# A change to a kernel

A Trainium2 kernel in raw Bass. Each change is traced through the code before it is run; then its result is given, and at the end why.

## The inputs

From the reference program:

~~~python
kernel_name = 'mk_seq_postln_d1_jaxref_r8_88af9b'
_drawn_inputs = setup_inputs
def setup_inputs(seed: int=0):
    np.random.seed(seed)
    _w = jnp.asarray
    def _L0_attn_setup():
        import jax, jax.numpy as jnp
        import numpy as np
        N_HEADS = 16
        MODEL_DIM = 128
        INPUT_DIM = 128
        HEAD_DIM = MODEL_DIM // N_HEADS
        key = jax.random.key(seed)
        k_x, k_wq, k_bq, k_wo, k_bo = jax.random.split(key, 5)
        B, S = (2, 256)
        x = jax.random.normal(k_x, (B, S, INPUT_DIM), dtype=jnp.float32)
        lim1 = 1.0 / np.sqrt(INPUT_DIM)
        w_qkv = jax.random.uniform(k_wq, (INPUT_DIM, 3 * MODEL_DIM), minval=-lim1, maxval=lim1, dtype=jnp.float32)
        b_qkv = jax.random.uniform(k_bq, (3 * MODEL_DIM,), minval=-lim1, maxval=lim1, dtype=jnp.float32)
        lim2 = 1.0 / np.sqrt(MODEL_DIM)
        w_out = jax.random.uniform(k_wo, (MODEL_DIM, MODEL_DIM), minval=-lim2, maxval=lim2, dtype=jnp.float32)
        b_out = jax.random.uniform(k_bo, (MODEL_DIM,), minval=-lim2, maxval=lim2, dtype=jnp.float32)
        return {'x': x, 'w_qkv': w_qkv, 'b_qkv': b_qkv, 'w_out': w_out, 'b_out': b_out}
    _L0_attn_in = _L0_attn_setup()
    def _L0_ffn_setup():
        import jax, jax.numpy as jnp
        import numpy as np
        D_MODEL, FF_DIM = (128, 256)
        N_SHARED, N_ROUTED, TOP_K = (1, 8, 2)
        BATCH, SEQ = (2, 256)
        key = jax.random.key(seed)
        ks = jax.random.split(key, 8)
        init = lambda k, shape: jax.random.normal(k, shape, jnp.float32) * 0.02
        x = jax.random.normal(ks[0], (BATCH, SEQ, D_MODEL), jnp.float32)
        Wg = init(ks[1], (D_MODEL, N_ROUTED))
        Ws1 = init(ks[2], (D_MODEL, FF_DIM))
        Ws3 = init(ks[3], (D_MODEL, FF_DIM))
        Ws2 = init(ks[4], (FF_DIM, D_MODEL))
        We1 = init(ks[5], (N_ROUTED, D_MODEL, FF_DIM))
        We3 = init(ks[6], (N_ROUTED, D_MODEL, FF_DIM))
        We2 = init(ks[7], (N_ROUTED, FF_DIM, D_MODEL))
        return {'x': x, 'Wg': Wg, 'Ws1': Ws1, 'Ws3': Ws3, 'Ws2': Ws2, 'We1': We1, 'We3': We3, 'We2': We2}
    _L0_ffn_in = _L0_ffn_setup()
    _d = {'L0_attn_x': _L0_attn_in['x'], 'L0_attn_w_qkv': _L0_attn_in['w_qkv'], 'L0_attn_b_qkv': _L0_attn_in['b_qkv'], 'L0_attn_w_out': _L0_attn_in['w_out'], 'L0_attn_b_out': _L0_attn_in['b_out'], 'L0_ffn_Wg': _L0_ffn_in['Wg'], 'L0_ffn_Ws1': _L0_ffn_in['Ws1'], 'L0_ffn_Ws3': _L0_ffn_in['Ws3'], 'L0_ffn_Ws2': _L0_ffn_in['Ws2'], 'L0_ffn_We1': _L0_ffn_in['We1'], 'L0_ffn_We3': _L0_ffn_in['We3'], 'L0_ffn_We2': _L0_ffn_in['We2']}
    _x0 = _d['L0_attn_x']
    _d['L0_attn_x'] = jax.random.normal(jax.random.fold_in(jax.random.key(seed), 1), (8, 512, 128), dtype=_x0.dtype)
    del _x0
    return _d
def setup_inputs(seed=0):
    import zlib
    import numpy as np
    out = dict(_drawn_inputs(seed))
    spreads = {}
    factors = {'L0_attn_w_qkv': 3.569,
     'L0_attn_b_qkv': 6.055,
     'L0_attn_w_out': 3.353,
     'L0_ffn_Wg': 8.0,
     'L0_ffn_Ws1': 8.0,
     'L0_ffn_Ws3': 8.0,
     'L0_ffn_Ws2': 8.0,
     'L0_ffn_We1': 8.0,
     'L0_ffn_We3': 8.0,
     'L0_ffn_We2': 8.0}
    for name, (base, spread) in spreads.items():
        noise = np.random.default_rng([zlib.crc32(name.encode()), seed]).standard_normal(out[name].shape)
        drawn = base * np.exp(spread * noise) if base else spread * noise
        out[name] = jnp.asarray(drawn.astype(out[name].dtype))
    for name, factor in factors.items():
        out[name] = (out[name] * factor).astype(out[name].dtype)
    return out
~~~

## The kernel

This version passes the check below. Parts that the changes do not touch are left out, as marked.

~~~python
from collections import namedtuple
from contextlib import ExitStack
import concourse.bass as bass
from concourse import mybir
F32 = mybir.dt.float32
F32R = mybir.dt.float32r
BF16 = mybir.dt.bfloat16
I32 = mybir.dt.int32
ALU = mybir.AluOpType
ACT = mybir.ActivationFunctionType
AX = mybir.AxisListType
P = 128
EPS = 1e-5
TOP_K = 2
class Jobs:
# ... lines 16 to 28 left out
    def at(self, b, i, at):
        inner = not isinstance(b, int)
# ... lines 31 to 38 left out
        if at == 2 and (inner or 0 <= s - 2 < self.quads):
            kinds.append("valsT")
# ... lines 41 to 51 left out
        if not inner:
            own += [(kind, -1, ii) for kind, ii, stage, step in self.SOONER if (stage, step) == (s, at)]
        return own
    def number(self, kind, b, i):
        if isinstance(b, int):
            return self.index[kind, 4 * b + i]
        return b * self.period + (self.index[kind, 8 + i] - 2 * self.period)
def layer(nc, x, w_qkv, b_qkv, w_out, b_out, wg, ws1, ws3, ws2, we1, we3, we2, out):
    B, S, D = x.shape
# ... lines 61 to 64 left out
    QUADS = B * S // P
    TILES = QUADS
# ... lines 67 to 79 left out
    jobs = Jobs(B)
# ... lines 81 to 84 left out
    with ctx:
# ... lines 86 to 89 left out
        def sem(name):
            return ctx.enter_context(nc.semaphore(name))
# ... lines 92 to 125 left out
        prob = sb("prob", [P, 2, 4, NCH, 512])
        pv_sb = sb("pv_sb", [P, 512])
        rden = sb("rden", [P, NCH, 4])
        vals = sb("vals", [P, NCH, 4, 4, HD])
        valsT = sb("valsT", [P, 512])
        xres = sb("xres", [P, NCH, D])
        res = sb("res", [P, NCH, D])
        stats = sb("stats", [P, NCH, 6])
        mv = sb("mv", [P, NCH, 2])
        veps = sb("veps", [P, NCH])
        half = sb("half", [P, NCH])
        rstd = sb("rstd", [P, NCH])
        x1 = sb("x1", [P, NCH, D])
        x1T = valsT
        rows = sb("rows", [P, NCH, TOP_K, ROW])
        ids_i = sb("ids_i", [P, NCH, TOP_K], I32)
        ge = sb("ge", [P, NCH, E])
        g = sb("g", [P, NCH, E])
        g2 = sb("g2", [P, NCH, E])
        tmp = sb("tmp", [P, NCH, E])
        hot = sb("hot", [P, TOP_K, NCH, E])
        both = sb("both", [P, NCH, E])
        top = sb("top", [P, TOP_K, NCH])
        pick = sb("pick", [P, NCH])
        tot = sb("tot", [P, NCH])
        before = sb("before", [P, NCH, E])
        count = sb("count", [P, E, NCH])
        cum = sb("cum", [P, E, NCH])
        fits = sb("fits", [P, E, NCH])
        held = sb("held", [P, E])
        held2 = sb("held2", [P, E])
        room = sb("room", [P, E])
        shift = sb("shift", [P, E])
        shift2 = sb("shift2", [P, E])
        more = sb("more", [P, E])
        ends = sb("ends", [P, E])
        end = sb("end", [P, 1])
        pos = sb("pos", [P, NCH, E])
        sel = sb("sel", [P, TOP_K, NCH, E])
        slot = sb("slot", [P, TOP_K, NCH])
        slot_i = sb("slot_i", [P, TOP_K, NCH], I32)
        all_ends = sb("all_ends", [P, B, E])
        iota_i = sb("iota_i", [P, E], I32)
        iota_e = sb("iota_e", [P, E])
        limits = sb("limits", [P, NCH])
        after_tile0 = sb("after_tile0", [P, E, NCH])
        ones = sb("ones", [P, P])
        lower = sb("lower", [P, P])
        scoreA = psum("scoreA", [P, 2, 2, 512])
        scoreB = psum("scoreB", [P, 2, 512])
        pvp = psum("pvp", [P, 512])
        shared = psum("shared", [P, 512])
        w_loaded = sem("w_loaded")
        experts_loaded = sem("experts_loaded")
        qkv_loaded = sem("qkv_loaded")
        bias_loaded = sem("bias_loaded")
        setup = sem("setup")
        wk_done = sem("wk_done")
        cleared = sem("cleared")
        ones_set = sem("ones_set")
        blank_done = sem("blank_done")
        passed = sem("passed")
        x_loaded = [sem("x_loaded0"), sem("x_loaded1")]
        job_ready = sem("job_ready")
        job_read = sem("job_read")
        split_step = sem("split_step")
        split_done = sem("split_done")
        parts_stored = sem("parts_stored")
        stack_loaded = [sem("stack_loaded0"), sem("stack_loaded1")]
        a_ready = sem("a_ready")
        max_done = sem("max_done")
        msplit_step = sem("msplit_step")
        m_loaded = sem("m_loaded")
        maxima_turned = sem("maxima_turned")
        v_ready = sem("v_ready")
        b_ready = sem("b_ready")
# ... lines 202 to 207 stand in the diff
        stats_done = sem("stats_done")
        mv_done = sem("mv_done")
        veps_done = sem("veps_done")
        rstd_done = sem("rstd_done")
        x1_done = sem("x1_done")
        x1_stored = sem("x1_stored")
        rows_done = sem("rows_done")
        const_done = sem("const_done")
        route_step = sem("route_step")
        place_step = sem("place_step")
        slots_placed = sem("slots_placed")
        ids_done = sem("ids_done")
        scattered = sem("scattered")
        CLEARED = 16 * (SLOTS // 8)
        CONSTS = 11
        high_done = sem("high_done")
        low_done = sem("low_done")
        SPLITS = [(QUADS - 2, at) for at in (1, 3, 5, 7)] + [(QUADS - 1, at) for at in (1, 3, 5, 6, 7)]
        PLACE_STEPS = 40
        CHOICE_STEPS = 18
        ROUTE_STEPS = 44
        CHOSEN = 14
        PLACED = 38
        def routed_to(b):
            if isinstance(b, int):
                return CHOICE_STEPS * min(b, B - 2) + ROUTE_STEPS * max(b - (B - 2), 0)
            return CHOICE_STEPS * b
        def need(eng, s, value):
            if isinstance(value, int) and value <= 0:
                return
            eng.wait_ge(s, value)
            if not isinstance(value, int) and eng.engine in ALONE:
                eng.sem_inc(passed, 1)
        def has(b, i, ahead):
            return not isinstance(b, int) or 0 <= 4 * b + i + ahead < QUADS
        def finishing(b):
            return not isinstance(b, int) or 1 <= b <= B
        def routing(b):
            return not isinstance(b, int) or 2 <= b <= B
        def run_stages(eng, stage):
            for s in range(-4, 8):
                stage(s // 4, s % 4)
            with eng.Fori(2, B - 1) as b:
                for i in range(4):
                    stage(b, i)
            for s in range(QUADS - 4, QUADS + 1):
                stage(s // 4, s % 4)
        CHOSEN_AT = {(0, 1): (0, 1), (0, 3): (2, 3), (0, 5): (4,), (0, 7): (5,), (1, 1): (6,), (1, 3): (7,)}
        CHOSEN_AT_END = {(0, 1): (0, 1), (0, 3): (2, 3), (0, 5): (4, 5), (0, 7): (6, 7)}
        def choose(dve, b, at):
            def done(n):
                dve.wait_ge(route_step, routed_to(b) + n)
            def per_tile(ap):
                return ap[:, :, None].broadcast_to([P, NCH, E])
            experts = iota_e[:, None, :].broadcast_to([P, NCH, E])
            if at == 0:
                need(dve, slots_placed, min(b, B - 2) if isinstance(b, int) else b)
                dve.tensor_scalar(tmp[:], ge[:], 1.0, None, ALU.add).then_inc(route_step, 1)
                done(1)
                dve.reciprocal(g[:], tmp[:]).then_inc(route_step, 1)
                done(2)
            elif at == 1:
                dve.tensor_reduce(top[:, 0, :], g[:], AX.X, ALU.max).then_inc(route_step, 1)
                done(3)
                dve.tensor_tensor(tmp[:], g[:], per_tile(top[:, 0, :]), ALU.is_lt).then_inc(route_step, 1)
            elif at == 2:
                done(4)
                dve.scalar_tensor_tensor(tmp[:], tmp[:], float(E), experts, ALU.mult, ALU.add) \
                   .then_inc(route_step, 1)
                done(5)
                dve.tensor_reduce(pick[:], tmp[:], AX.X, ALU.min).then_inc(route_step, 1)
            elif at == 3:
                done(6)
                dve.tensor_tensor(hot[:, 0], experts, per_tile(pick[:]), ALU.is_equal).then_inc(route_step, 1)
                done(7)
                dve.scalar_tensor_tensor(g2[:], hot[:, 0], -2.0, g[:], ALU.mult, ALU.add).then_inc(route_step, 1)
# ... lines 284 to 308 left out
        def read_counts(dve, b, bank, read):
            dve.wait_ge(route_step, routed_to(b) + 17)
            if isinstance(b, int) and b >= B - 2:
# ... lines 312 to 319 left out
        def read_counts_job(dve, b):
            n = jobs.number("counts", b, 1)
            dve.wait_ge(job_ready, n + 1)
# ... lines 323 to 391 left out
        def place_rows(pool, b):
# ... lines 393 to 402 left out
            need(pool, job_read, jobs.number("counts", b + 2, 1) + 1)
# ... lines 404 to 443 left out
            done(23)
            pool.tensor_scalar(shift2[:], shift2[:], float(P), None, ALU.mult).then_inc(place_step, 1)
            done(24)
            op(shift2[:], shift2[:], room[:], ALU.subtract)
            done(25)
            op(shift2[:], shift2[:], shift[:], ALU.subtract)
            done(26)
            op(tmp[:], tmp[:], by_tile(shift2[:]), ALU.mult)
            done(27)
            op(pos[:], pos[:], tmp[:], ALU.add)
            done(28)
            op(sel[:], hot[:], pos[:, None].broadcast_to([P, TOP_K, NCH, E]), ALU.mult)
            done(29)
            op(sel[:, :, :, 0:4], sel[:, :, :, 0:4], sel[:, :, :, 4:8], ALU.add)
            done(30)
            op(sel[:, :, :, 0:2], sel[:, :, :, 0:2], sel[:, :, :, 2:4], ALU.add)
            done(31)
            op(slot[:], sel[:, :, :, 0], sel[:, :, :, 1], ALU.add)
            done(32)
            pool.tensor_copy(slot_i[:], slot[:]).then_inc(slots_placed, 1)
        def move_state(pool, b):
            def done(n):
                need(pool, place_step, PLACE_STEPS * b + n)
            used, added = fits[:, :, 0], fits[:, :, 2]
            pool.tensor_scalar(used, more[:], 0.0, None, ALU.is_gt).then_inc(place_step, 1)
            pool.tensor_scalar(added, more[:], float(P), None, ALU.mult).then_inc(place_step, 1)
            done(33)
            pool.tensor_tensor(shift2[:], shift2[:], used, ALU.mult).then_inc(place_step, 1)
            done(34)
            pool.tensor_tensor(room[:], room[:], added, ALU.add).then_inc(place_step, 1)
            done(35)
            pool.tensor_tensor(shift[:], shift[:], shift2[:], ALU.add).then_inc(place_step, 1)
            pool.tensor_copy(held[:], held2[:]).then_inc(place_step, 1)
            pool.tensor_copy(end[:], ends[:, E - 1:E]).then_inc(place_step, 1)
            pool.tensor_copy(all_ends[:, bass.ds(b, 1), :], ends[:, None, :]).then_inc(place_step, 1)
            done(PLACE_STEPS)
        def copy_rows(pool, b):
            need(pool, x1_done, b + 1)
            need(pool, scattered, CLEARED + 16 * NCH * TOP_K * b)
            for j in range(TOP_K):
                pool.tensor_copy(rows[:, :, j, 0:D], x1[:]).then_inc(rows_done, 1)
            need(pool, ids_done, b)
            pool.tensor_copy(rows[:, :, :, D].bitcast(I32), ids_i[:]).then_inc(rows_done, 1)
            need(pool, rows_done, 3 * (b + 1))
            pool.tensor_scalar(ids_i[:], ids_i[:], NCH * P * TOP_K, None, ALU.add).then_inc(ids_done, 1)
        def scatter_rows(pool, b, copies):
            if isinstance(b, int) and b >= B - 2:
                need(pool, route_step, routed_to(b) + PLACED)
            else:
                need(pool, slots_placed, b + 1)
            for n in copies:
                t, j = divmod(n, TOP_K)
                pool.indirect_dma_start(slots_dram, bass.IndirectOffsetOnAxis(ap=slot_i[:, j, t:t + 1], axis=0),
                                        rows[:, t, j, :], None).then_inc(scattered, 16)
        def count_rows(pe, bank):
            both_flat = both[:].rearrange("p t e -> p (t e)")
            pe.matmul(bank[:, 0:NCH * E], lower[:], both_flat, start=True, stop=True)
            return pe.matmul(bank[:, NCH * E:2 * NCH * E], ones[:], both_flat, start=True, stop=True)
        def pe_job(pe, kind, b, i):
            q = 4 * b + i
            need(pe, job_read, jobs.number(kind, b, i))
            if kind == "xT":
                pe.wait_ge(x_loaded[i % 2], 16 * (2 * b + 2 + i // 2 + 1))
                ins = pe.transpose(shared[:, 0:P], xin[:, i % 2, :], ident[:])
            elif kind == "qkv":
                if isinstance(b, int) and b < 0:
                    pe.wait_ge(setup, SETUP_STEPS)
                    pe.wait_ge(wk_done, 1)
                if has(b, i, 4):
                    pe.matmul(shared[:, 0:P], wq[:], xT[:, i, :], start=True, stop=True)
                    ins = pe.matmul(shared[:, P:2 * P], wk[:], xT[:, i, :], start=True, stop=True)
                if has(b, i, 1):
                    for h in range(4):
                        for low in range(4):
                            ins = pe.matmul(shared[32 * low:32 * low + 32, 2 * P + 32 * h:2 * P + 32 * h + 32],
                                            xT[:, (i + 1) % 4, 32 * h:32 * h + 32],
                                            wv[:].rearrange("p (q l) d -> p l q d", l=4)[:, low],
# ... lines 521 to 526 stand in the diff
                for c in range(NCH):
                    ins = pe.transpose(shared[:, c * P:(c + 1) * P],
                                       vals[:, c].rearrange("p g h d -> p (g h d)"), ident[:])
            elif kind == "proj":
                pe.wait_ge(w_loaded, 16 * 7)
                for c in range(NCH):
                    ins = pe.matmul(shared[:, c * P:(c + 1) * P], valsT[:, c * P:(c + 1) * P], w_o[:],
                                    start=True, stop=True)
            elif kind == "x1T":
                pe.wait_ge(x1_done, b)
                for c in range(NCH):
                    ins = pe.transpose(shared[:, c * P:(c + 1) * P], x1[:, c, :], ident[:])
            elif kind == "counts":
                pe.wait_ge(route_step, routed_to(b - 2) + CHOSEN)
                ins = count_rows(pe, shared)
            elif kind == "gate":
                for c in range(NCH):
                    ins = pe.matmul(shared[:, c * E:(c + 1) * E], x1T[:, c * P:(c + 1) * P], w_g[:],
                                    start=True, stop=True)
            ins.then_inc(job_ready, 1)
        def act_job(act, kind, b, i):
            q = 4 * b + i
            act.wait_ge(job_ready, jobs.number(kind, b, i) + 1)
            if kind == "xT":
                act.activation(xT[:, i, :], shared[:, 0:P], ACT.Copy).then_inc(job_read, 1)
            elif kind == "qkv":
                if has(b, i, 4):
                    need(act, split_done, q + 4)
                    if isinstance(b, int) and q == -4:
                        act.wait_ge(bias_loaded, 32)
                    for k in range(2):
                        last = act.activation(qk32[:, k].rearrange("p h t -> p (h t)"), shared[:, k * P:(k + 1) * P],
                                              ACT.Identity, bias=bq[:, k:k + 1])
                if has(b, i, 1):
                    need(act, v_ready, q + 1)
                    last = act.activation(v_raw[:].rearrange("p h c d -> p (h c d)"), shared[:, 2 * P:3 * P],
                                          ACT.Copy)
                last.then_inc(job_read, 1)
            elif kind == "oT":
                act.activation(valsT[:], shared[:], ACT.Copy).then_inc(job_read, 1)
            elif kind == "x1T":
                act.activation(x1T[:], shared[:], ACT.Copy).then_inc(job_read, 1)
            elif kind == "gate":
                need(act, route_step, routed_to(b - 2) + 1)
                act.activation(ge[:].rearrange("p t e -> p (t e)"), shared[:, 0:NCH * E], ACT.Exp,
                               scale=-1.0).then_inc(job_read, 1)
        def dve_job(dve, kind, b, i):
            q = 4 * b + i
            dve.wait_ge(job_ready, jobs.number(kind, b, i) + 1)
            if kind == "valsT":
                bank = shared[:].rearrange("p (q h c) -> p q h c", q=NCH, h=4)
                dve.wait_ge(job_read, jobs.number(kind, b, i))
                dve.reciprocal(rden[:], bank[:, :, :, HD]).then_inc(rden_done, 1)
                dve.wait_ge(rden_done, q - 1)
                if i == 2:
                    if not isinstance(b, int) or b >= 1:
                        dve.wait_ge(job_ready, jobs.number("oT", b, 1) + 1)
                dve.tensor_tensor(vals[:, :, (i - 2) % 4], bank[:, :, :, 0:HD],
                                  rden[:, :, :, None].broadcast_to([P, NCH, 4, HD]), ALU.mult) \
                    .then_inc(job_read, 1)
            elif kind == "proj":
                dve.wait_ge(xres_done, b)
                need(dve, x1_done, b - 1)
                dve.tensor_tensor(res[:], shared[:].rearrange("p (q d) -> p q d", d=D), xres[:], ALU.add) \
                   .then_inc(job_read, 1)
        def turn_maxima(dve, q, parity):
            maxima = mx[:, parity].rearrange("p h q -> p (h q)")
            dve.wait_ge(max_done, 8 * (q + 1))
            need(dve, maxima_turned, q)
            dve.tensor_scalar(m2[:, 0, :], maxima, -1.0, None, ALU.mult).then_inc(msplit_step, 1)
            need(dve, msplit_step, 2 * q + 1)
            dve.scalar_tensor_tensor(m2[:, 1, :], maxima, -1.0, m2[:, 0, :], ALU.mult, ALU.subtract) \
               .then_inc(msplit_step, 1)
            need(dve, msplit_step, 2 * q + 2)
            need(dve, m_loaded, 64 * q)
            dve.transpose(mT[:], m2[:].rearrange("p m x -> p (m x)")).then_inc(maxima_turned, 1)
        def statistics(dve, b, at):
            if at == 1:
                dve.wait_ge(job_read, jobs.number("proj", b, 2) + 1)
# ... lines 606 to 655 left out
        def x_high(act, b):
            act.wait_ge(xT_ready, b + 1)
            need(act, hT_ready, 4 * (b - 1))
            act.activation(ebT_high[:, b % 2, :], xT_bank, ACT.Copy).then_inc(xT_high_done, 1)
# ... lines 660 to 663 left out
        def attention_sync(sp):
            sp.dma_start(w_raw[:], w_qkv.rearrange("i (c k d) -> i c k d", k=3, d=HD)).then_inc(qkv_loaded, 16)
            def load_x(b, i):
                if has(b, i, 2):
                    bb, ii = (b, i - 2) if i > 1 else (b - 1, i + 2)
                    need(sp, job_ready, jobs.number("xT", bb, ii) + 1)
# ... lines 670 to 694 left out
            def stage(b, i):
                q = 4 * b + i
                if isinstance(b, int) and q == -3:
                    load_x(-1, 2)
                    load_x(-1, 3)
                if has(b, i, 4) and not (isinstance(b, int) and q < 0):
                    load_x(b, i)
                if has(b, i, 3):
# ... lines 703 to 712 left out
                ramp = isinstance(b, int) and q < 0
                if has(b, i, 1) and not ramp:
                    load_maxima()
                if has(b, i, 3):
                    need(sp, parts_stored, 16 * (n + 1))
                    if has(b, i, -1):
                        need(sp, b_ready, 16 * q)
                    st = (i + 3) % 4
                    if isinstance(b, int) and n < 4:
# ... lines 722 to 730 left out
                if has(b, i, 1) and ramp:
                    load_maxima()
                if finishing(b) and i == 0:
                    if not isinstance(b, int) or b > 1:
                        need(sp, job_read, jobs.number("proj", b - 1, 2) + 1)
# ... lines 736 to 739 left out
                if isinstance(b, int) and 0 <= q < 8:
                    load_expert_weights(q)
            run_stages(sp, stage)
            need(sp, pv_done, QUADS - 1)
# ... lines 744 to 746 left out
        def attention_gpsimd(pool):
# ... lines 748 to 755 left out
            def scattering(b):
                return routing(b) and not (isinstance(b, int) and b == B)
# ... lines 758 to 763 left out
                pool.dma_start(slots_dram[n * 8 * P:(n + 1) * 8 * P, :].rearrange("(p r) d -> p r d", p=P),
                               blank[:, None, :].broadcast_to([P, 8, ROW])).then_inc(scattered, 16)
            def stage(b, i):
                q = 4 * b + i
                if scattering(b) and i == 3:
                    if has(b, i, 3):
                        need(pool, stack_loaded[(i + 3) % 2], 16 * STACK_DMAS * (2 * b + (i + 3) // 2 + 1))
                    scatter_rows(pool, b - 2, SCATTERED_AT[i, 0])
                if has(b, i, 4):
                    n = q + 4
                    need(pool, job_read, jobs.number("qkv", b, i) + 1)
                    need(pool, parts_stored, 16 * n)
                    need(pool, split_done, n)
                    pool.tensor_copy(parts[:, :, :, 0, :], qk32[:]).then_inc(split_step, 1)
                    need(pool, split_step, 3 * n + 1)
                    pool.tensor_tensor(qkr[:], qk32[:], parts[:, :, :, 0, :], ALU.subtract).then_inc(split_step, 1)
                    need(pool, split_step, 3 * n + 2)
                    pool.tensor_copy(parts[:, :, :, 1, :], qkr[:]).then_inc(split_step, 1)
                    need(pool, split_step, 3 * n + 3)
                    pool.tensor_tensor(parts[:, :, :, 2, :], qkr[:], parts[:, :, :, 1, :], ALU.subtract) \
                        .then_inc(split_done, 1)
                if isinstance(b, int) and q == -4:
                    columns_of_blanks()
                if has(b, i, 1):
                    need(pool, job_read, jobs.number("qkv", b, i) + 1)
                    need(pool, pv_done, q)
                    pool.wait_ge(w_loaded, 16 * 7)
                    pool.tensor_tensor(v[:, (i + 1) % 2, :, :, 0:HD], v_raw[:],
                                       bv[:, None].broadcast_to([P, 4, NCH, HD]), ALU.add).then_inc(v_ready, 1)
                if finishing(b) and i == 2:
                    deviation(pool, b)
                    need(pool, rstd_done, b)
                    need(pool, x1_stored, 64 * (b - 1))
                    need(pool, rows_done, 3 * (b - 1))
                    if not isinstance(b, int) or b > 1:
                        need(pool, job_read, jobs.number("x1T", b - 1, 3) + 1)
                    for c in range(NCH):
                        ins = pool.tensor_scalar(x1[:, c, :], res[:, c, :], mv[:, c, 0:1], rstd[:, c:c + 1],
                                                 ALU.subtract, ALU.mult)
                    ins.then_inc(x1_done, 1)
                if routing(b) and i == 0:
                    copy_rows(pool, b - 2)
                if scattering(b) and i == 1:
                    need(pool, const_done, CONSTS)
                    place_rows(pool, b - 2)
                if scattering(b) and i >= 2:
                    scatter_rows(pool, b - 2, SCATTERED_AT[i, 1])
                if scattering(b) and i == 3:
                    move_state(pool, b - 2)
                if finishing(b) and i == 0:
                    need(pool, xr_loaded, 64 * b)
                    pool.tensor_tensor(xres[:], xres[:], b_o[:, None, :].broadcast_to([P, NCH, D]), ALU.add) \
                        .then_inc(xres_done, 1)
                if isinstance(b, int) and -1 <= q < SLOTS // 8 - 1:
                    clear_slots(q + 1)
                if isinstance(b, int) and q == 0:
                    routing_constants()
                if isinstance(b, int) and b == 1 and i == 3:
                    pool.wait_ge(scattered, CLEARED)
            def routing_constants():
                pool.iota(iota_i[:], pattern=[[1, E]], base=0, channel_multiplier=0).then_inc(const_done, 1)
                pool.memset(ones[:], 1.0).then_inc(const_done, 1)
                pool.memset(after_tile0[:], 1.0).then_inc(const_done, 1)
                for low in range(4):
                    pool.wait_ge(const_done, 3 + low)
                    pool.iota(ids_i[32 * low:32 * low + 32], pattern=[[TOP_K * 4, NCH], [1, TOP_K]],
                              base=1 + TOP_K * low, channel_multiplier=TOP_K * NC).then_inc(const_done, 1)
                pool.wait_ge(const_done, 7)
                pool.affine_select(out=lower[:], in_=ones[:], compare_op=ALU.is_gt, fill=0.0, base=0,
                                   pattern=[[1, P]], channel_multiplier=-1).then_inc(const_done, 1)
                pool.tensor_copy(iota_e[:], iota_i[:]).then_inc(const_done, 1)
                pool.tensor_scalar(limits[:], iota_i[:, 0:NCH], float(P), None, ALU.mult).then_inc(const_done, 1)
                pool.memset(after_tile0[:, :, 0:1], 0.0).then_inc(const_done, 1)
            run_stages(pool, stage)
        def attention_scalar(act):
            act.wait_ge(qkv_loaded, 16)
            act.activation(wk[:].rearrange("p (d c) -> p c d", d=HD), w_raw[:, :, 1, :], ACT.Copy).then_inc(wk_done, 1)
            def stage(b, i):
                q = 4 * b + i
                if has(b, i, -2):
                    act.wait_ge(pv_done, q - 1)
# ... lines 845 to 851 stand in the diff
                            if has(b, i, 0):
                                act.wait_ge(b_ready, 16 * q + 4 * j + 2 * u + c + 1)
                                if j == 0 and u == 0 and c == 0:
                                    need(act, pv_done, q - 1)
                                act.activation(prob[:, i % 2, j, 2 * u + c, :], scoreB[:, c], ACT.Exp,
                                               scale=SCALE).then_inc(exp_done, 1)
                        for kind, bb, ii in jobs.at(b, i, 2 * j + u):
                            if kind not in ("valsT", "proj", "counts"):
                                act_job(act, kind, bb, ii)
            run_stages(act, stage)
# ... lines 862 to 868 stand in the diff
                dve.tensor_copy(w13_high[:, e], w13[:, e]).then_inc(high_done, 1)
                dve.wait_ge(high_done, e + 1)
                dve.tensor_tensor(w13_low[:, e], w13[:, e], w13_high[:, e].bitcast(F32), ALU.subtract) \
                   .then_inc(low_done, 1)
# ... lines 873 to 878 stand in the diff
                        dve.wait_ge(a_ready, 8 * (q + 2) + at + 1)
                        dve.tensor_reduce(mx[:, i % 2, at // 2, at % 2 * 2:at % 2 * 2 + 2], scoreA[:, at % 2], AX.X,
                                          ALU.max).then_inc(max_done, 1)
                    for kind, bb, ii in jobs.at(b, i, at):
                        if kind in ("valsT", "proj"):
                            dve_job(dve, kind, bb, ii)
                    if isinstance(b, int) and q == QUADS and at == 7:
                        x_low(dve, 0)
                    if i == 0 and at % 2 and routing(b):
                        if at == 1:
                            dve.wait_ge(job_read, jobs.number("gate", b - 1, 3) + 1)
                            dve.wait_ge(const_done, CONSTS)
                        for piece in (CHOSEN_AT_END if isinstance(b, int) and b == B else CHOSEN_AT)[0, at]:
                            choose(dve, b - 2, piece)
                    if i == 1 and (1, at) in CHOSEN_AT and routing(b):
                        for piece in CHOSEN_AT[1, at]:
                            choose(dve, b - 2, piece)
                    if i == 1 and at == 4 and routing(b):
                        read_counts_job(dve, b)
                    if i == 2 and finishing(b):
                        statistics(dve, b, at)
                    if isinstance(b, int) and (q, at) in SPLITS:
                        split_weights(SPLITS.index((q, at)))
            dve.memset(v[:], 0.0).then_inc(cleared, 1)
            dve.memset(ks[64:96, 0], 1.0).then_inc(ones_set, 1)
            dve.memset(ks[64:96, 1], 1.0).then_inc(ones_set, 1)
            dve.memset(half[:], -0.5).then_inc(cleared, 1)
            for state in (held, room, shift, end):
                dve.memset(state[:], 0.0).then_inc(cleared, 1)
            dve.memset(blank[:], 0.0).then_inc(cleared, 1)
            dve.memset(ks[64:96, 2], 1.0).then_inc(ones_set, 1)
            dve.memset(ks[64:96, 3], 1.0).then_inc(ones_set, 1)
            dve.wait_ge(cleared, CLEARS)
            run_stages(dve, stage)
        def attention_tensor(pe):
            pe.wait_ge(setup, 2)
            for n in range(4):
                pe.matmul(pvp[:, 0:P], ident[:], ident[:], start=True, stop=True)
            def warm(times, columns):
                for n in range(times):
                    pe.matmul(pvp[:, 0:columns], wq[:], w_raw[:].rearrange("p c k d -> p (c k d)")[:, 0:columns],
                              start=True, stop=True)
            def stage(b, i):
                q = 4 * b + i
                if isinstance(b, int) and q == -2:
                    warm(8, 3 * P)
                if has(b, i, 2):
                    pe.wait_ge(stack_loaded[i % 2], 16 * STACK_DMAS * (2 * b + i // 2 + 2))
                def score_a(at, c):
                    if has(b, i, 2):
                        st, j, qc = (i + 2) % 4, at // 2, at % 2 * 2 + c
                        if c == 0:
                            need(pe, max_done, 8 * (q + 2) + at - 1)
                        ins = pe.matmul(scoreA[:, at % 2, c], qs[0:KR, st, j, qc * P:(qc + 1) * P],
                                        ks[0:KR, st, j, :], start=True, stop=True)
                        if c == 1:
                            ins.then_inc(a_ready, 1)
                def score_b(at, c):
                    if has(b, i, 0):
                        j, kc = at // 2, at % 2 * 2 + c
                        if at == 0 and c == 0:
                            pe.wait_ge(m_loaded, 64 * (q + 1))
                        need(pe, exp_done, 16 * q + 2 * at + c - 1)
                        pe.matmul(scoreB[:, c], ks[0:KM, i, j, kc * P:(kc + 1) * P], qs[0:KM, i, j, :],
                                  start=True, stop=True).then_inc(b_ready, 1)
                for at in range(8):
                    j, u = at // 2, at % 2
                    score_a(at, 0)
                    score_b(at, 0)
                    score_a(at, 1)
                    score_b(at, 1)
                    for kind, bb, ii in jobs.at(b, i, at):
                        if kind == "xT" and isinstance(b, int) and q == -3 and at == 7:
                            warm(1, 3 * P)
                        pe_job(pe, kind, bb, ii)
                    if isinstance(b, int) and q in (-2, -1) and not jobs.at(b, i, at) or \
                            isinstance(b, int) and q == 0 and u:
                        warm(1, 2 * P)
                    if isinstance(b, int) and q == QUADS and at == 4:
                        turn_x(pe, 0)
                    if u == 1 and has(b, i, -1):
                        if j == 0:
# ... lines 961 to 966 stand in the diff
                        if j == 3:
                            ins.then_inc(pv_done, 1)
            run_stages(pe, stage)
        late = prob[:, 1].rearrange("p h c t -> p (h c t)")
        used = [0]
        def lb(shape, dt=F32):
            n = 1
            for d in shape:
                n *= d
            flat = late[:, used[0]:used[0] + n]
            used[0] += n
            assert used[0] <= 4 * NCH * 512
            if dt != F32:
                flat = flat.bitcast(dt)
            if len(shape) == 1:
                return flat
            names = "abcd"[:len(shape)]
            dims = dict(zip(names, shape))
            return flat.rearrange(f"p ({' '.join(names)}) -> p {' '.join(names)}", **dims)
        owner_i = lb([P], I32)
        silu = lb([2, F])
        silu_shared = lb([2, 512])
        gatedT_shared = lb([2, NFC, 512])
        eb = lb([2 * NBUF, ROW])
        gatedT = lb([4, NFC * P])
        yo = lb([NBUF, D])
        block_no = lb([1])
        block_no_i = lb([1], I32)
        turn = lb([B, E])
        passed_ends = lb([B, E])
        fst = lb([4, 6])
        fmv = lb([4, 2])
        fve = lb([4])
        fneg = lb([4])
        frs = lb([4])
        fmr = lb([4])
        owner = lb([1])
        late_owner = shared[0:1, 0:P]
        BESIDE = {0: ("valsT", "counts"), 1: ("oT",), 2: ("proj",), 7: ("x1T",), 8: ("gate",)}
        COUNT_AT, OWNER_AT = 16, 24
        STAGE_OF = {"counts": 1, "valsT": 1, "oT": 1, "proj": 2, "x1T": 3, "gate": 3}
        early = prob[:, 0].rearrange("p h c t -> p (h c t)")
        yb = early[:, TILES * D:TILES * D + 2 * 4 * TOP_K * D].rearrange("p (b c j d) -> p b c j d", b=2, c=4, j=TOP_K)
        z = early[:, TILES * D + 2 * 4 * TOP_K * D:][:, 0:3 * 4 * D].rearrange("p (b c d) -> p b c d", b=3, c=4)
        y2_rows = y2_dram[1:1 + TOP_K * TILES * P, :].rearrange("(b p c j) d -> b p (c j d)", p=P, c=NCH, j=TOP_K)
        STEPS = 4 * B
        G = SLOTS // NBUF
        late_const = sem("late_const")
        counts_ready = sem("counts_ready")
        counts_read = sem("counts_read")
        owner_done = sem("owner_done")
        owner_ready = sem("owner_ready")
        routed = sem("routed")
        block_loaded = [sem(f"block_loaded{n}") for n in range(2 * NBUF)]
        siluT_done = sem("siluT_done")
        gatedT_done = sem("gatedT_done")
        ys_ready = sem("ys_ready")
        sum_done = sem("sum_done")
        h_gT_ready = sem("h_gT_ready")
        y_ebT_ready = sem("y_ebT_ready")
        ebT_high_done = sem("ebT_high_done")
        vector_done = sem("vector_done")
        silu_done = sem("silu_done")
        y_done = sem("y_done")
        y_stored = [sem(f"y_stored{n}") for n in range(NBUF)]
        yb_loaded = [sem(f"yb_loaded{r}") for r in range(2)]
        last_half_loaded = sem("last_half_loaded")
        pair_done = sem("pair_done")
        z_done = sem("z_done")
        fstats_done = sem("fstats_done")
        fmv_done = sem("fmv_done")
        fve_done = sem("fve_done")
        frs_done = sem("frs_done")
        fmr_done = sem("fmr_done")
        norm_done = sem("norm_done")
        out_stored = [sem(f"out_stored{r}") for r in range(3)]
        Group = namedtuple("Group", "k m odd")
# ... lines 1044 to 1050 left out
        def ended(g, back):
            if isinstance(g.k, int) and not 0 <= g.k - back < B:
# ... lines 1053 to 1068 left out
        def exists(k, r, back=0):
            return not isinstance(k, int) or 0 <= NBUF * k + r - back < BLOCKS
# ... lines 1071 to 1078 left out
        def gT_bank(r):
            return (pvp, shared)[r % 2][:, 0:F]
        def y_bank(r):
            return scoreB[:, r % 2, 0:D]
        def moe_gpsimd(pool):
            pool.wait_ge(pv_done, QUADS)
# ... lines 1085 to 1118 left out
        def moe_sync(sp):
# ... lines 1120 to 1130 left out
            def block(g, r):
                k = g.k
                n = NBUF * k + r
                if exists(k, r) or isinstance(k, int) and k <= G + 1:
# ... lines 1135 to 1143 left out
        def moe_vector(dve):
            def beside(n):
                if n == 0:
                    dve_job(dve, "valsT", B, 1)
# ... lines 1148 to 1163 left out
                elif n == 9:
                    dve.wait_ge(job_read, jobs.number("gate", B, 3) + 1)
# ... lines 1166 to 1217 left out
            def add_sum(batch, c):
# ... lines 1219 to 1221 left out
                dve.tensor_tensor(to, to, xsum[:, n, c] if isinstance(n, int) else
# ... lines 1223 to 1289 left out
        def moe_scalar(act):
# ... lines 1291 to 1301 left out
            def ebT_round(r, n):
                act.wait_ge(y_ebT_ready, n + 1)
                need(act, h_gT_ready, n - 3)
                act.activation(ebT_highs[:, r % 4], ebT_bank(r), ACT.Copy).then_inc(ebT_high_done, 1)
# ... lines 1306 to 1311 left out
            def store_out(batch):
                need(act, norm_done, 4 * (batch.n + 1))
                act.dma_start(out_rows[batch.n] if isinstance(batch.n, int) else
# ... lines 1315 to 1317 left out
            def block(g, r):
# ... lines 1319 to 1325 left out
                if exists(k, r, 4):
# ... lines 1327 to 1330 left out
                    act.activation(yo[:, c, :], y_bank(r), ACT.Copy,
# ... lines 1332 to 1348 left out
        def moe_tensor(pe):
# ... lines 1350 to 1358 left out
            def beside(n):
                for kind in BESIDE.get(n, ()):
                    pe_job(pe, kind, B, STAGE_OF[kind])
                if n == COUNT_AT:
                    pe.wait_ge(job_read, jobs.total)
# ... lines 1364 to 1480 left out
~~~

## The check

Each version is built for the chip and then run in the instruction-level simulator with its race detector on. The run must end, and the outputs must be finite and agree with the reference within bounds. A version can fail by a data race, a semaphore race, a deadlock, NaN or inf, wrong values, a read of memory that it has not written, or a refusal by the build. The simulator fills memory that was never written with NaN and refuses most reads of bytes that still belong to an earlier tile. The race detector takes semaphore waits and drains, with what follows from them, as order. Queue order serves between TensorE's matmuls and transposes, except in the row-tile case below; on another engine it does not order a compute instruction's write after an earlier compute instruction's read, whatever the distance. It also counts as data races, when nothing orders them, two engines on one PSUM bank and 32-partition quadrant, reads included; two matmuls from different row tiles of one tiling mode into one bank and quadrant; and two Pool instructions in which different Q7 cores both read or both write the same 16 partitions, the cores being counted from each operand's start partition. A wait on an engine's compute instruction covers its earlier compute instructions. Most reads of SBUF or PSUM bytes last written under another tensor's name are refused, padding included.

## Change 1, to the kernel above

~~~diff
--- before.py
+++ after.py
@@ -202,6 +202,7 @@
         exp_done = sem("exp_done")
         pv_done = sem("pv_done")
         pv_copied = sem("pv_copied")
+        pv_half_copied = sem("pv_half_copied")
         rden_done = sem("rden_done")
         xr_loaded = sem("xr_loaded")
         xres_done = sem("xres_done")
@@ -521,6 +522,7 @@
                                             start=True, stop=True)
             elif kind == "valsT":
                 pe.wait_ge(pv_copied, q - 1)
+                need(pe, pv_half_copied, min(q - 1, QUADS - 1) if isinstance(q, int) else q - 1)
                 for c in range(NCH):
                     ins = pe.transpose(shared[:, c * P:(c + 1) * P], pv_sb[:, c * P:(c + 1) * P], ident[:])
             elif kind == "oT":
@@ -845,7 +847,7 @@
                     if has(b, i, -3):
                         bb, ii = (b, i - 1) if i else (b - 1, 3)
                         act.wait_ge(job_ready, jobs.number("valsT", bb, ii) + 1)
-                    act.activation(pv_sb[:], pvp[:], ACT.Copy).then_inc(pv_copied, 1)
+                    act.activation(pv_sb[:, 0:256], pvp[:, 0:256], ACT.Copy).then_inc(pv_copied, 1)
                 for j in range(4):
                     for u in range(2):
                         for c in range(2):
@@ -862,7 +864,8 @@
             x_high(act, 0)
             act.wait_ge(pv_done, QUADS)
             act.wait_ge(job_ready, jobs.number("valsT", B, 0) + 1)
-            act.activation(pv_sb[:], pvp[:], ACT.Copy).then_inc(pv_copied, 1)
+            act.activation(pv_sb[:, 0:256], pvp[:, 0:256], ACT.Copy)
+            act.activation(pv_sb[:, 256:512], pvp[:, 256:512], ACT.Copy).then_inc(pv_copied, 1)
         def attention_vector(dve):
             def split_weights(e):
                 dve.wait_ge(experts_loaded, 16 * 7)
@@ -873,6 +876,12 @@
             def stage(b, i):
                 q = 4 * b + i
                 for at in range(8):
+                    if at == 0 and has(b, i, -2):
+                        dve.wait_ge(pv_done, q - 1)
+                        if has(b, i, -3):
+                            bb, ii = (b, i - 1) if i else (b - 1, 3)
+                            dve.wait_ge(job_ready, jobs.number("valsT", bb, ii) + 1)
+                        dve.tensor_copy(pv_sb[:, 256:512], pvp[:, 256:512]).then_inc(pv_half_copied, 1)
                     if at == 0 and has(b, i, 1):
                         turn_maxima(dve, q + 1, (i + 1) % 2)
                     if has(b, i, 2):
@@ -961,6 +970,7 @@
                             pe.wait_ge(exp_done, 16 * q)
                             pe.wait_ge(v_ready, q)
                             need(pe, pv_copied, q - 1)
+                            need(pe, pv_half_copied, q - 1)
                         for h in range(4):
                             ins = pe.matmul(pvp[32 * h:32 * h + 32, :], v[:, (i - 1) % 2, h, j, :],
                                             prob[:, (i - 1) % 2, h, j, :], start=(j == 0), stop=(j == 3))
~~~

### Trace

1. The diff, hunk by hunk.
 - Semaphores: adds `pv_half_copied`.
 - `pe_job`, kind `valsT`: adds a wait on `pv_half_copied` at `min(q - 1, QUADS - 1)`, or `q - 1` in the loop.
 - `attention_scalar` stage: the ScalarE copy `pv_sb[:] <- pvp[:]` shrinks to columns 0:256 and still increments `pv_copied`.
 - `attention_scalar` tail: the last full copy becomes two ScalarE copies, 0:256 and 256:512, with the increment on the second.
 - `attention_vector` stage: at `at == 0` VectorE waits on `pv_done` and `job_ready`, then copies `pv_sb[:, 256:512] <- pvp[:, 256:512]` and increments `pv_half_copied`.
 - `attention_tensor`: the matmuls into `pvp` gain `need(pe, pv_half_copied, q - 1)`.

2. Sizes. `x` is (8, 512, 128), so B = 8, S = 512, `QUADS` = 4096/128 = 32. `run_stages` gives q = -4..7, then b = 2..6 in the loop (taking `Fori(2, B - 1)` as end-exclusive, q = 8..27), then q = 28..32. That is each q from -4 to 32 once.

3. Counts of `pv_half_copied`. `has(b, i, -2)` needs 0 <= q - 2 < 32, so q = 2..32 runs the VectorE copy: 31 increments. After stage q the value is q - 1. The PE wait before the pv matmuls at stage q is q - 1: at q = 1 it is 0 and `need` returns; at q = 2 it is 1, given by the stage 2 copy; at q = 20 it is 19, given by the stage 20 copy; at q = 32 it is 31, the total. All reachable.

4. The `valsT` wait. `BESIDE` and the tail run `valsT` with b = B, i = 1, so q = 33 and the uncapped value would be 32, above the total of 31. `min(32, 31)` = 31, and the last quad is copied whole by ScalarE at the tail, which gives `pv_copied` = 32. The job at q = 32 waits for 31 on both. The cap fits.

5. Do the earlier VectorE waits close a cycle? VectorE at stage q now waits for `pv_done` >= q - 1 before `turn_maxima(q + 1)`. At q = 2 that is `pv_done` >= 1, from PE's stage 1 at `at` = 7. To get there PE needs `exp_done` 16 and more for `score_b`, `m_loaded` 64 * 2, and `max_done` up to 8 * 3 + 6 in `score_a` at `at` = 7. The maxima for q = 1 were turned in VectorE's stage 0, and the `tensor_reduce` work for scores at stage 1 comes in VectorE's stage 1. None of it lies behind the new wait. A middle trip, q = 20, waits for 19 from PE's stage 19, whose inputs come from VectorE's stage 19 and earlier. The `job_ready` wait names `valsT` of q - 1, which PE issues in stage q - 1 and which waits for `pv_half_copied` q - 2, given in VectorE's stage q - 1. No cycle appears in the printed lines.

6. The destination. `pv_sb` is read by PE in the `valsT` transposes. VectorE's next write at stage q waits for `job_ready` past `valsT` of q - 1, so that read has ended; at q = 2 there is no earlier reader and `has(b, i, -3)` is false. ScalarE and VectorE write disjoint columns, 0:256 and 256:512. Before transposing, PE waits for both semaphores. The SBUF side is ordered.

7. The tail. ScalarE writes `pv_sb[:, 256:512]` after VectorE wrote it at stage 32. ScalarE waits for `job_ready` of `valsT` (B, 0), and PE started that job only after `pv_half_copied` 31, so the write after write is ordered. The first tail copy has no increment, but the increment on the second covers earlier ScalarE instructions. All tail reads of `pvp` are on one engine.

8. The source. `pvp = psum("pvp", [P, 512])` in fp32 is 512 * 4 = 2048 bytes per partition, exactly one PSUM bank, with all four quadrants. Columns 0:256 are bytes 0..1023 and columns 256:512 are bytes 1024..2047 of that same bank. Does splitting by columns keep the engines apart? The Trainium skill's PSUM page says two engines on one bank and quadrant collide, ScalarE read with VectorE read included, at disjoint columns too. Splitting by columns gives no separation, so for this split, directly or through a chain, only a semaphore between the two readers could.

9. Is there such an order? Take q = 2. ScalarE runs `act.wait_ge(pv_done, 1)` and then reads `pvp[:, 0:256]`. VectorE runs `dve.wait_ge(pv_done, 1)` and then reads `pvp[:, 256:512]`. Neither waits for the other's `pv_copied` or `pv_half_copied`; only PE waits for those, later at `at` = 1 of the stage. At q = 20 both wait for `pv_done` 19 and for the same `job_ready` value. Those are common predecessors, not an order between the reads. Could VectorE's earlier work follow ScalarE's copy of this quad? Its preceding instructions belong to stage q - 1, and the copy of this quad on ScalarE is issued at the start of stage q. Could ScalarE's copy follow VectorE's read indirectly? What ScalarE has already waited on at that point is exponentials and jobs of stage q - 1, fed by PE instructions issued before PE's stage q wait on `pv_half_copied` q - 1. PE is the only reader of that value, and it reads it after both copies are due. The pair is open in both directions.

10. Legality of the new operands: VectorE may read PSUM and write SBUF, fp32, element-aligned. PE's overwrites of `pvp` wait for both copies. One more semaphore stays a small growth; its total cannot be formed from the printed lines.

11. Weighing: counts, the capped wait, the destination and progress hold. The two reads of the `pvp` bank by ScalarE and VectorE are unordered in all 31 stages, first at q = 2, with disjoint columns giving no protection. That is certain on every schedule for a detector that counts bank and quadrant reads. The forecast is a data race, in the form of a PSUM bank conflict.

Verdict before the run: it fails with a data race (chance of passing: 3 in 100).

### Result

The version failed with a data race.

~~~text
PsumBankConflict: PSUM bank conflict (core 0): Activation READ(pvp) and the earlier DVE READ(pvp) both use PSUM bank 6, partitions 0-31, and nothing orders them: the earlier instruction is DVE instruction #53 and engine Activation is only synchronized with DVE instructions through #50.
Prior Instruction I-3811 : DVE TensorCopy wait:S[pv_done]>=1 out=[dt.float32@pv_sb_set+256:[[512, 128], [1, 256]]] in=[dt.float32@pvp_set+256:[[512, 128], [1, 256]]]  update:S[pv_half_copied]++1
Current Instruction I-2107 : ACT Activation wait:S[pv_done]>=1 out=[dt.float32@pv_sb_set:[[512, 128], [1, 256]]] in=[dt.float32@pvp_set:[[512, 128], [1, 256]], 0, 1, 0] func=ActivationFunctionType.Copy  update:S[pv_copied]++1
~~~

## Trying a fix

Steps 8 and 9 found it: the message pairs Activation's and DVE's reads of `pvp` in bank 6, partitions 0-31, both behind only `pv_done` >= 1. Either an order or disjoint quadrants would do; splitting by partitions keeps both copies free to overlap.

~~~diff
--- before.py
+++ after.py
@@ -848,5 +848,5 @@
                         bb, ii = (b, i - 1) if i else (b - 1, 3)
                         act.wait_ge(job_ready, jobs.number("valsT", bb, ii) + 1)
-                    act.activation(pv_sb[:, 0:256], pvp[:, 0:256], ACT.Copy).then_inc(pv_copied, 1)
+                    act.activation(pv_sb[0:64, :], pvp[0:64, :], ACT.Copy).then_inc(pv_copied, 1)
                 for j in range(4):
                     for u in range(2):
@@ -882,5 +882,5 @@
                             bb, ii = (b, i - 1) if i else (b - 1, 3)
                             dve.wait_ge(job_ready, jobs.number("valsT", bb, ii) + 1)
-                        dve.tensor_copy(pv_sb[:, 256:512], pvp[:, 256:512]).then_inc(pv_half_copied, 1)
+                        dve.tensor_copy(pv_sb[64:128, :], pvp[64:128, :]).then_inc(pv_half_copied, 1)
                     if at == 0 and has(b, i, 1):
                         turn_maxima(dve, q + 1, (i + 1) % 2)
~~~

ScalarE takes quadrants 0 and 1, VectorE 2 and 3, so the concurrent reads share no quadrant and the writes no bytes. The `valsT` transposes and `pvp` overwrites still wait for both semaphores; counts and space stay unchanged. The tail's two full-partition ScalarE copies follow VectorE's last copy through PE's wait for 31 and `pv_done` 32. A later fault that the first message hid, in left-out lines or progress, is the remaining risk, and looks small. Chance of passing: 90 in 100.

The patched version passed the check.

The pass confirms that reads of disjoint quadrants clear the conflict, and that all 31 stages run to the end with the early VectorE waits; the patched version was not run on a chip. The patch cures the fault with no added order. It gives up the split by columns: both engines still copy, and may overlap, but each copy now covers all 512 columns of 64 partitions in place of 256 columns of 128, so ScalarE's copy is again as many columns wide as before change 1. The tail's two column copies share one engine and need no mending.

## Why change 1 failed

The deciding rule, in the check and in the Trainium skill's PSUM page, goes by bank and 32-partition quadrant, reads included. Before the change ScalarE alone read `pvp` in these stages, and PE's overwrites waited for `pv_copied`. A chip would be harmed when the reads overlap, which is likely since common waits release both: the same page reports `PSUM_COLLISION` and mostly wrong data. Not run on a chip.

The trace in hindsight. Steps 8 and 9 decided it, and the message confirms the pair that step 9 put at q = 2. The recounts hold: 31 increments for q = 2..32, the cap `min(32, 31)` at q = 33, and `max_done` 8 * 3 + 6 = 30. Step 2 rested on a reading of `Fori(2, B - 1)`, which it marked. Step 5's absence of a cycle reached only the printed lines, and the failing run stopped at the conflict. The patched version keeps every wait of the change and runs to its end, which supports steps 3 to 5, the orders in step 6 and step 7; it does not test step 6's split of the destination by columns, since it splits by partitions. Step 8's closing words, "only a semaphore between the two readers could", hold for this split by columns of one bank, with a chain of semaphores through another engine counted in; the patched version separates the readers by quadrant instead.

To carry over. When a PSUM evacuation is split between ScalarE and VectorE, work out the banks in bytes and the quadrants in partitions, and where both meet look for an order between the two reads, through a semaphore or a chain of them. Separate columns of one bank, or a shared wait on the producer, give no order; separate banks or separate quadrants need none between the two reads.
